# A change to a kernel

A Trainium2 kernel in raw Bass. Each change is traced through the code before it is run; then its result is given, and at the end why.

## The inputs

From the reference program:

~~~python
kernel_name = 'mk_early_fusion_d1_tok_img1024_r4_c27348'
~~~

The reference program's inputs, by name, type and shape:

~~~text
x: float32 [4, 512, 256, 4]
txt: float32 [4, 77, 256]
L0_tok_weight: float32 [256, 4]
L0_tok_weighted_sum: float32 [256, 256]
L0_attn_gate_w1: float32 [256, 64]
L0_attn_gate_b1: float32 [64]
L0_attn_gate_w2: float32 [64, 32]
L0_attn_gate_b2: float32 [32]
L0_attn_U_w: float32 [256, 32]
L0_attn_V_w: float32 [256, 32]
L0_attn_conv_w: float32 [256, 3]
L0_attn_out_w: float32 [32, 256]
L0_attn_out_b: float32 [256]
L0_ffn_rhs: float32 [256, 256]
~~~

## The kernel

This version passes the check below. Parts that the changes do not touch are left out, as marked.

~~~python
from contextlib import ExitStack
import concourse.bass as bass
from concourse import mybir
P = 128
F32 = mybir.dt.float32
F32R = mybir.dt.float32r
BF16 = mybir.dt.bfloat16
I16 = mybir.dt.int16
ALU = mybir.AluOpType
ACT = mybir.ActivationFunctionType
AX_X = mybir.AxisListType.X
LN_EPS = 1e-5
INT8_MAX = 127.0
SCALE_FLOOR = 1e-12
ROUND = 12582912.0
LOW_ZERO = 16384.0
STEP = 16
GROUP_AT = dict(
    stats=(2, 7, 14, 25, 32, 43, 53, 60),
    rstd=(0, 4, 9, 16, 23, 32, 40, 47),
    norm=(4, 13, 23, 36, 45, 60, 71, 79),
    turn=(193, 322, 433, 593, 674, 817, 1009, 1017),
    move=(6, 16, 26, 38, 50, 62, 76, 82),
    hidden=(225, 369, 465, 625, 753, 849, 1012, 1021),
    relu=(11, 20, 34, 41, 57, 65, 81, 84),
# ... lines 26 to 44 left out
ITEM_AT = dict(
# ... lines 46 to 54 left out
    lscale=(19, 20, 29, 42, 43, 48, 53, 57, 59, 65, 69, 71),
# ... lines 56 to 59 left out
    fin=(30, 34, 41, 49, 51, 52, 63, 64),
)
TXT_AT = dict(turn=289, hidden=321, gates=337, stats=4, uv=13, norm=9, move=12, relu=15,
              sigmoid=18, rstd=2)
RHS_AT = dict(turn=370, low=0, round=12, out=17, fold=24, fold_low=55, high=0, fold_high=68)
DIAG_AT = 3
WARM_AT = {1033: 1, 1036: 1, 1038: 1, 1040: 2, 1042: 2, 1044: 2, 1047: 5, 1048: 7, 1049: 2, 1050: 1, 1051:
           1, 1052: 1}
FIN_ON_DVE = 8
PLAIN = 1
BY_DMA = 3
RING = 3
X_SLOTS = 3
WARM_FIRST = 4
def early_fusion_kernel(nc, x0, x, ws, wt, txt, par, rhs, out, B, HI, T, D, ND, GH, R):
    CB = D // P
    KC = CB * ND
    L = HI + T
    PAIR = 2 * P
    HALVES = HI // PAIR
    GROUPS = B * HALVES
    ITEMS_PER_B = HALVES + 1
    ITEMS = B * ITEMS_PER_B
    TB = B * T
    assert HALVES == 2 and CB == 2 and KC == 8 and ND == 4 and GH + 2 * R == P
    C_WCAT = 0
    C_CONV = C_WCAT + CB * P
    C_OUTB = C_CONV + CB * 3
# ... lines 88 to 90 left out
    C_OUTW = C_W2 + P
    PAR = C_OUTW + D
    def item(j):
        b, i = divmod(j, ITEMS_PER_B)
        return b, i, (2 if i < HALVES else 1), (P if i < HALVES else T)
    LAST = ITEMS - ITEMS_PER_B
    TAPS_ON_PE = GROUPS - HALVES
    PLACES = max(max(places) for table in (GROUP_AT, ITEM_AT) for places in table.values()) + 1
    def groups(place, stage):
        return [g for g, at in enumerate(GROUP_AT[stage]) if at == place]
    def items(place, stage):
        return [j for j, at in enumerate(ITEM_AT[stage]) if at == place]
    RANGES = [(0, PAIR - 1), (PAIR - 1, L)]
    GLOB_RANGES = [(0, PAIR), (PAIR, L)]
    with ExitStack() as ctx:
        def sb(name, shape, dt=F32):
            return ctx.enter_context(nc.sbuf_tensor(name, shape, dt))
        def sem(name):
            return ctx.enter_context(nc.semaphore(name))
# ... lines 110 to 141 left out
        sum_txt = sb("sum_txt", [P, TB])
        csum = sb("csum", [P, 2, HI])
        glob = sb("glob", [HALVES * R, 2, PAIR + T])
        glob3 = sb("glob3", [3 * R, 2, L], F32R)
        outw3 = sb("outw3", [3 * R, D], F32R)
        stats2 = sb("stats2", [P, ITEMS, 2, 9])
        mv2 = sb("mv2", [P, ITEMS, 2, 2])
        rstd2 = sb("rstd2", [P, ITEMS, 2])
        amax = sb("amax", [P, ITEMS, 2])
        nstep = sb("nstep", [P, ITEMS, 2])
        lscale = sb("lscale", [P, ITEMS, 2])
        qmul = sb("qmul", [P, ITEMS, 2])
        xc = sb("xc", [P, 4, 2, D])
        v = sb("v", [P, 2, 2, D])
        qT = sb("qT", [P, 2, CB, PAIR], BF16)
        tmp = sb("tmp", [P, 2, 2, D])
        fin = sb("fin", [P, 4, 2, D])
        rmax = sb("rmax", [P, CB])
        rscale = sb("rscale", [P, CB])
        rinv = sb("rinv", [P, CB])
        qrhs = sb("qrhs", [P, CB, D], BF16)
        rs_row = sb("rs_row", [P, D])
        srhs_high = sb("srhs_high", [P, CB, D], F32R)
        srhs_low = sb("srhs_low", [P, CB, D], F32R)
        qT_wide = sb("qT_wide", [P, 2, CB, PAIR], F32R)
        xn_txt = tmp[0:T, :, :, :].rearrange("p n t d -> p (n t) d")
        vr = fin[:, 0, :, :]
        def bank(name):
            return ctx.enter_context(nc.psum_tensor(name, [P, 512], F32))
        h_ps = [bank(f"h_ps{n}") for n in range(4)]
        xt_ps = bank("xt_ps")
        uvg_ps = bank("uvg_ps")
        qt_ps = bank("qt_ps")
        acc_ps = bank("acc_ps")
        def h_of(g):
            return h_ps[g % 4][:, :].rearrange("p (t c) -> p t c", t=2)
        def h_item(j):
            b, i, _, _ = item(j)
            if i == HALVES and b == B - 2:
                return h_of(HALVES * b)
            if i == HALVES and b == B - 1:
                return h_of(HALVES * b - 1)
            return h_of(HALVES * b + min(i, HALVES - 1))
        def wait_fin(eng, j):
            if j < FIN_ON_DVE:
                eng.wait_ge(fin_pool, j + 1)
            else:
                eng.wait_ge(fin_dve, j - FIN_ON_DVE + 1)
        x_flat = x_sb[:, :, :, :].rearrange("p s k t -> p (s k t)")
        h2 = x_flat[:, X_SLOTS * KC * PAIR - 4 * 2 * D:].rearrange("p (n t d) -> p n t d", n=4, t=2)
        SRHS = X_SLOTS * KC * PAIR - 4 * 2 * D - CB * D
        srhs = x_flat[:, SRHS:SRHS + CB * D].rearrange("p (c d) -> p c d", c=CB)
        xt_v = xt_ps[:, :].rearrange("p (c t) -> p c t", c=CB)
        qt_v = qt_ps[:, :].rearrange("p (c t) -> p c t", c=CB)
        q16_v = qt_ps[:, 0:D].bitcast(BF16).rearrange("p (c t) -> p c t", c=CB)
        v_low = v[:, :, :, :].bitcast(BF16).rearrange("p n t (d h) -> p n t d h", h=2)
        acc_v = acc_ps[:, :].rearrange("p (t c) -> p t c", t=2)
        wcat = par_sb[:, C_WCAT:C_CONV].rearrange("p (c m) -> p c m", c=CB)
        conv_in = par_sb[:, C_CONV:C_OUTB].rearrange("p (c k) -> p c k", c=CB)
        conv = conv_minus
        outb = par_sb[:, C_OUTB:C_B1]
        b1 = par_sb[0:GH, C_B1:C_B1 + 1]
        b2 = par_sb[0:HALVES * R, C_B2:C_B2 + 1]
        w2 = par_sb[:, C_W2:C_OUTW]
        outw = par_sb[0:R, C_OUTW:PAR]
        HID, URO, VRO = slice(0, GH), slice(GH, GH + R), slice(GH + R, P)
        LOADS = [(0, 1, 2, 4, 6, KC), (0, KC // 2, KC)] + [(0, KC // 2, KC)] * (GROUPS - 2)
# ... lines 209 to 214 left out
        par_loaded = sem("par_loaded")
        rhs_loaded = sem("rhs_loaded")
        out_stored = [sem(f"out_stored{n}") for n in range(4)]
        ident_zero = sem("ident_zero")
        ident_ready = sem("ident_ready")
        ident16_ready = sem("ident16_ready")
        ones_ready = sem("ones_ready")
        edges_ready = sem("edges_ready")
        txt_cleared = sem("txt_cleared")
        eps_ready = sem("eps_ready")
        minus_ready = sem("minus_ready")
        conv_minus_ready = sem("conv_minus_ready")
        w_tok_ready = sem("w_tok_ready")
        w_high_ready = sem("w_high_ready")
        w_low_ready = sem("w_low_ready")
        high_loaded = [[sem(f"high_loaded{r}_{n}") for n in range(2)] for r in range(RING)]
        chip_high_ready = [sem(f"chip_high_ready{n}") for n in range(2)]
        chip_low_ready = [sem(f"chip_low_ready{n}") for n in range(2)]
        negated = [sem(f"negated{n}") for n in range(2)]
# ... lines 234 to 262 left out
        hid_ready = sem("hid_ready")
        us_ready = sem("us_ready")
# ... lines 265 to 280 left out
        qmul_ready = sem("qmul_ready")
        v_ready = sem("v_ready")
        qt_done = sem("qt_done")
        qT_ready = sem("qT_ready")
        acc_done = sem("acc_done")
        acc_read = sem("acc_read")
        h2_ready = sem("h2_ready")
        fin_pool = sem("fin_pool")
        fin_dve = sem("fin_dve")
        def load_x(eng, g, n):
            k = slice(LOADS[g][n], LOADS[g][n + 1])
            src = x[g - 1, :, k, :] if g else x0[k, :, :].rearrange("k p t -> p k t")
            eng.dma_start(x_sb[:, g % X_SLOTS, k, :], src).then_inc(x_loaded[g][n], 16)
        HALF_KC = [slice(0, KC // 2), slice(KC // 2, KC)]
        def turn_of(g):
            return 16 * ((g - BY_DMA) // RING + 1)
# ... lines 297 to 318 left out
        def _(pool):
            steps = [0]
            def then_wait(ins):
                steps[0] += 1
                ins.then_inc(pool_step, 1)
                pool.wait_ge(pool_step, steps[0])
# ... lines 325 to 329 left out
            def rsqrt(out_ap, var_ap, done):
                nc.gpsimd.tensor_tensor(out_ap, var_ap, exponent[0:out_ap.shape[0], 0:out_ap.shape[1]],
                                        ALU.pow).then_inc(done, 1)
            def coefficients(rows, first, n, done):
                rows, which = slice(0, rows), slice(first, first + n)
                nc.gpsimd.tensor_tensor(coef1[rows, which, :], mv1[rows, which, 0:3:2],
                                        rstd1[rows, which, :].broadcast_to([rows.stop, n, 2]),
                                        ALU.mult).then_inc(done, 1)
            def gated(g):
                b = g // HALVES
                if b >= 2:
                    pool.wait_ge(glob_high, 2 * HALVES * (b - 1))
                    pool.wait_ge(glob_low, HALVES * (b - 1))
                pool.wait_ge(gate_ready, b + 1)
                pool.wait_ge(us_ready, HALVES * (b + 1))
                nc.gpsimd.tensor_tensor(glob[:, b % 2, 0:PAIR], gate[:, b % 2, :], us[:, b % 2, :],
                                        ALU.mult).then_inc(glob_ready, 1)
                if b == 0:
                    pool.wait_ge(txt_gate, 1)
                    pool.wait_ge(txt_cleared, 1)
                pool.wait_ge(us_txt_ready, b + 1)
                nc.gpsimd.tensor_tensor(glob[:, b % 2, PAIR:PAIR + T], gate_txt[:, b * T:(b + 1) * T],
                                        us_txt[:, b % 2, :], ALU.mult).then_inc(glob_ready, 1)
            def load_high(g):
                if g == BY_DMA:
                    pool.wait_ge(x_loaded[BY_DMA - 1][-1], 16)
                if g >= PLAIN + RING:
                    pool.wait_ge(tok_done, g - RING + 1)
                for n, k in enumerate(HALF_KC):
                    nc.gpsimd.dma_start(x_high[:, g % RING, k, :], x[g - 1, :, k, :]).then_inc(high_loaded[g % RING][n],
                                                                                            16)
            def add_x(g, n):
                pool.wait_ge(negated[n], g - BY_DMA + 1)
                nc.gpsimd.dma_start(x_low[:, g % RING, HALF_KC[n], :], x[g - 1, :, HALF_KC[n], :],
                                    accum_op=ALU.add).then_inc(low_ready[g % RING][n], 16)
            for place in range(PLACES):
                for g in groups(place, "cast"):
# ... lines 367 to 383 left out
                    coefficients(P, 2 * g, 2, coef1_ready)
                for j in items(place, "rstd"):
                    _, _, nt, rows = item(j)
                    pool.wait_ge(var2_ready, j + 1)
                    rsqrt(rstd2[0:rows, j, 0:nt], mv2[0:rows, j, 0:nt, 1], rstd2_ready)
                for j in items(place, "lscale"):
                    _, _, nt, rows = item(j)
                    pool.wait_ge(qmul_ready, j + 1)
                    pool.wait_ge(rstd2_ready, j + 1)
                    nc.gpsimd.tensor_tensor(lscale[0:rows, j, 0:nt], nstep[0:rows, j, 0:nt], rstd2[0:rows, j, 0:nt],
                                            ALU.mult).then_inc(lscale_ready, 1)
                for j in items(place, "round"):
                    _, _, nt, rows = item(j)
                    pool.wait_ge(qmul_ready, j + 1)
                    if j >= 2:
                        pool.wait_ge(qt_done, j - 1)
                    for t in range(nt):
                        last = nc.gpsimd.tensor_scalar(v[0:rows, j % 2, t, :], xc[0:rows, j % 4, t, :],
                                                       qmul[0:rows, j, t:t + 1], ROUND + LOW_ZERO,
                                                       ALU.mult, ALU.add)
                    last.then_inc(v_ready, 1)
                for g in groups(place, "gated"):
                    gated(g)
                for j in items(place, "fin"):
                    if j < FIN_ON_DVE:
                        _, _, nt, rows = item(j)
                        pool.wait_ge(acc_read, j + 1)
                        pool.wait_ge(h2_ready, j + 1)
                        if j >= 4:
                            pool.wait_ge(out_stored[j % 4], 16 * (j // 4))
                        nc.gpsimd.tensor_tensor(fin[0:rows, j % 4, 0:nt, :], tmp[0:rows, j % 2, 0:nt, :],
                                                h2[0:rows, j % 4, 0:nt, :], ALU.add).then_inc(fin_pool, 1)
        @block.scalar
        def _(act):
# ... lines 418 to 423 left out
            def tap_diags():
                act.wait_ge(par_loaded, 16)
                nc.scalar.activation(conv_minus[:, :, :], conv_in, ACT.Copy, scale=-1.0).then_inc(conv_minus_ready, 1)
                act.wait_ge(conv_minus_ready, 1)
                act.wait_ge(ident_ready, 1)
                nc.scalar.activation(ident16[:, :], ident[:, :], ACT.Copy).then_inc(ident16_ready, 1)
                for c in range(CB):
                    for n, tap in enumerate((0, 2)):
                        last = nc.scalar.activation(tap_diag[:, c, n, :], ident[:, :], ACT.Copy,
                                                    scale=conv[:, c, tap:tap + 1])
                last.then_inc(diag_ready, 1)
            def split_high():
                for k in HALF_KC:
                    act.wait_ge(w_tok_ready, k.stop)
                    nc.scalar.activation(w_high[:, k, :], w_tok[:, k, :], ACT.Copy).then_inc(w_high_ready, 1)
            def chip_high(g, n):
                act.wait_ge(x_loaded[g][n], 16)
                if g - RING >= PLAIN:
                    act.wait_ge(tok_done, g - RING + 1)
                nc.scalar.activation(x_high[:, g % RING, HALF_KC[n], :], x_sb[:, g % X_SLOTS, HALF_KC[n], :],
                                     ACT.Copy).then_inc(chip_high_ready[n], 1)
            def rhs_fold_high():
                act.wait_ge(srhs_ready, 1)
                nc.scalar.activation(srhs_high[:, :, :], srhs[:, :, :], ACT.Copy).then_inc(srhs_rounded, 1)
            def negate(g, n):
                act.wait_ge(high_loaded[g % RING][n], turn_of(g))
                if g >= PLAIN + RING:
                    act.wait_ge(tok_done, g - RING + 1)
                nc.scalar.activation(x_low[:, g % RING, HALF_KC[n], :], x_high[:, g % RING, HALF_KC[n], :], ACT.Copy,
                                     scale=-1.0).then_inc(negated[n], 1)
            def txt_norm():
                act.wait_ge(txt_coef, 1)
                for b in range(B):
                    n = 2 * GROUPS + b
                    last = nc.scalar.activation(xn_txt[:, b, :], txt_sb[:, b, :], ACT.Identity,
                                                scale=coef1[0:T, n, 1:2], bias=coef1[0:T, n, 0:1])
                last.then_inc(txt_normed, 1)
            def txt_move():
                act.wait_ge(txt_turned, 1)
                for c, ps in enumerate((acc_ps, qt_ps)):
                    nc.scalar.activation(xnT[:, c, :, 1 + HI:1 + L],
                                         ps[:, 0:TB].rearrange("p (b t) -> p b t", b=B),
                                         ACT.Copy).then_inc(txt_xnT, 1)
            def txt_relu():
                act.wait_ge(txt_uvg, 1)
                act.wait_ge(par_loaded, 16)
                nc.scalar.activation(hid_txt[:, :], uvg_ps[HID, 0:TB], ACT.Relu, scale=-1.0, bias=b1).then_inc(txt_hid, 1)
            def outw_split():
                act.wait_ge(par_loaded, 16)
                for n in (0, 1):
                    nc.scalar.activation(outw3[n * R:(n + 1) * R, :], outw, ACT.Copy).then_inc(outw_high, 1)
            def txt_sigmoid():
                act.wait_ge(txt_gate_ps, 1)
                nc.scalar.activation(gate_txt[R:2 * R, :], uvg_ps[0:R, 0:TB], ACT.Sigmoid,
                                     bias=b2[0:R, :]).then_inc(txt_gate, 1)
            def put_txt(b):
                j = ITEMS_PER_B * b + HALVES
                act.wait_ge(h2_ready, j if b < B - 2 else j - 1 if b < B - 1 else LAST - 1)
                nc.scalar.activation(h_item(j)[0:T, 0, :], txt_sb[:, b, :], ACT.Copy).then_inc(txt_put, 1)
            def conv_mid(g):
                b, half = divmod(g, HALVES)
                lo, hi = RANGES[half]
                if b >= 2 and half == 0:
                    act.wait_ge(mix_done, ITEMS_PER_B * (b - 1))
                act.wait_ge(xnT_ready, g + 1)
                if half == HALVES - 1:
                    act.wait_ge(txt_xnT, 2)
                for c in range(CB):
                    nc.scalar.activation(convT[:, b % 2, c, lo:hi], xnT[:, c, b, 1 + lo:1 + hi], ACT.Identity,
                                         scale=conv[:, c, 1:2], bias=outb[:, c:c + 1]).then_inc(conv_start, 1)
            for place in range(PLACES):
                for g in groups(place, "move"):
                    b, half = divmod(g, HALVES)
                    act.wait_ge(xt_done, g + 1)
                    nc.scalar.activation(xnT[:, :, b, 1 + half * PAIR:1 + (half + 1) * PAIR], xt_v,
                                         ACT.Copy).then_inc(xnT_ready, 1)
                for g in groups(place, "relu"):
                    act.wait_ge(uvg_done, g + 1)
# ... lines 502 to 504 left out
                    nc.scalar.activation(hid[half * GH:(half + 1) * GH, b % 2, :], uvg_ps[HID, 0:PAIR], ACT.Relu,
                                         scale=-1.0, bias=b1).then_inc(hid_ready, 1)
                for g in groups(place, "sigmoid"):
                    b = g // HALVES
# ... lines 509 to 511 left out
                    nc.scalar.activation(gate[:, b % 2, :], xt_ps[0:HALVES * R, 0:PAIR], ACT.Sigmoid,
                                         bias=b2).then_inc(gate_ready, 1)
                for g in groups(place, "high"):
                    b, half = divmod(g, HALVES)
# ... lines 516 to 519 left out
                    for n in (half, 2):
                        nc.scalar.activation(glob3[n * R:(n + 1) * R, b % 2, lo:hi],
                                             glob[half * R:(half + 1) * R, b % 2, 0:hi - lo],
                                             ACT.Copy).then_inc(glob_high, 1)
                for j in items(place, "ints"):
                    _, _, nt, rows = item(j)
                    act.wait_ge(qt_done, j + 1)
                    if j >= 2:
                        act.wait_ge(acc_done, j - 1)
                    dst = qT if j < FIN_ON_DVE else qT_wide
                    nc.scalar.activation(dst[:, j % 2, :, 0:nt * rows], q16_v[:, :, 0:nt * rows].bitcast(I16),
                                         ACT.Copy, bias=-LOW_ZERO).then_inc(qT_ready, 1)
                for g in groups(place, "norm"):
                    act.wait_ge(coef1_ready, g + 1)
                    if g >= 2:
                        act.wait_ge(xt_done, g - 1)
                    for t in range(2):
                        last = nc.scalar.activation(xn[:, g % 2, t, :], h_of(g)[:, t, :], ACT.Identity,
                                                    scale=coef1[:, 2 * g + t, 1:2], bias=coef1[:, 2 * g + t, 0:1])
                    last.then_inc(xn_ready, 1)
                for j in items(place, "centre"):
                    _, _, nt, rows = item(j)
                    act.wait_ge(var2_ready, j + 1)
                    if j >= 4:
                        act.wait_ge(v_ready, j - 3)
                    for t in range(nt):
                        last = nc.scalar.activation(xc[0:rows, j % 4, t, :], h_item(j)[0:rows, t, :],
                                                    ACT.Identity, scale=-1.0, bias=mv2[0:rows, j, t, 0:1])
                    last.then_inc(xc_ready, 1)
                for j in items(place, "keep"):
                    _, _, nt, rows = item(j)
                    act.wait_ge(var2_ready, j + 1)
                    if j >= 4:
                        wait_fin(act, j - 4)
                    nc.scalar.activation(h2[0:rows, j % 4, 0:nt, :], h_item(j)[0:rows, 0:nt, :],
                                         ACT.Copy).then_inc(h2_ready, 1)
                if place == TXT_AT["norm"]:
                    txt_norm()
# ... lines 558 to 583 left out
        def _(dve):
            steps = [0]
            def then_wait(ins):
                steps[0] += 1
                ins.then_inc(dve_step, 1)
                dve.wait_ge(dve_step, steps[0])
            nc.vector.memset(ones[:, :], 1.0).then_inc(ones_ready, 1)
            nc.vector.memset(xnT[:, :, :, 0:1], 0.0)
            nc.vector.memset(xnT[:, :, :, L + 1:L + 2], 0.0).then_inc(edges_ready, 1)
            nc.vector.memset(us_txt[0:R, :, :], 0.0)
            nc.vector.memset(gate_txt[0:R, :], 0.0).then_inc(txt_cleared, 1)
            nc.vector.memset(mv1[:, :, 2:3], -1.0).then_inc(minus_ready, 1)
            nc.vector.memset(stats1[:, :, 6:8], 0.0)
            nc.vector.memset(stats2[:, :, :, 6:8], 0.0)
            nc.vector.memset(stats1[:, :, 8:9], D * LN_EPS)
            nc.vector.memset(stats2[:, :, :, 8:9], D * LN_EPS).then_inc(eps_ready, 1)
            dve.wait_ge(eps_ready, 1)
            for kc in range(KC):
                c, d = divmod(kc, ND)
                if d == 0:
                    dve.wait_ge(ws_loaded[c], 16)
                if c == 0:
                    dve.wait_ge(wt_spread, d + 1)
                nc.vector.tensor_tensor(w_tok[:, kc, :], ws_sb[:, c, :], wt_ps[d], ALU.mult).then_inc(w_tok_ready, 1)
            def statistics(stats, mv, src, nt, rows, done):
                for t in range(nt):
                    last = nc.vector.bn_stats(stats[0:rows, t, 0:6], src(t))
                then_wait(last)
                for t in range(nt):
                    last = nc.vector.bn_aggr(mv[0:rows, t, 0:2], stats[0:rows, t, :])
                last.then_inc(done, 1)
            TX = 2 * GROUPS
            def txt_stats():
                dve.wait_ge(txt_loaded, 16)
                statistics(stats1[:, TX:TX + B, :], mv1[:, TX:TX + B, :], lambda b: txt_sb[:, b, :], B, T, txt_var)
            def split_low():
                for n, k in enumerate(HALF_KC):
                    dve.wait_ge(w_high_ready, n + 1)
                    nc.vector.tensor_tensor(w_low[:, k, :], w_tok[:, k, :], w_high[:, k, :].bitcast(F32),
                                            ALU.subtract).then_inc(w_low_ready, 1)
            def chip_low(g, n):
                dve.wait_ge(chip_high_ready[n], g - PLAIN + 1)
                nc.vector.tensor_tensor(x_low[:, g % RING, HALF_KC[n], :], x_sb[:, g % X_SLOTS, HALF_KC[n], :],
                                        x_high[:, g % RING, HALF_KC[n], :].bitcast(F32),
                                        ALU.subtract).then_inc(chip_low_ready[n], 1)
            def rhs_round():
                dve.wait_ge(rhs_loaded, 16)
                then_wait(nc.vector.tensor_reduce(rmax[:, :], rhs_sb[:, :, :], AX_X, ALU.max,
                                                  apply_absolute_value=True))
                then_wait(nc.vector.tensor_scalar(rscale[:, :], rmax[:, :], SCALE_FLOOR, 1.0 / INT8_MAX,
                                                  ALU.max, ALU.mult))
                then_wait(nc.vector.reciprocal(rinv[:, :], rscale[:, :]))
                for c in range(CB):
                    last = nc.vector.tensor_scalar(vr[:, c, :], rhs_sb[:, c, :], rinv[:, c:c + 1], ROUND, ALU.mult,
                                                   ALU.add)
                last.then_inc(rhs_rounded, 1)
            def outw_low():
                dve.wait_ge(outw_high, 2)
                nc.vector.tensor_tensor(outw3[2 * R:3 * R, :], outw, outw3[0:R, :].bitcast(F32), ALU.subtract)
            def txt_uv_out():
                dve.wait_ge(txt_uvg, 1)
                nc.vector.tensor_copy(u_txt[VRO, :], uvg_ps[URO, 0:TB])
                for b in range(B):
                    at = slice(b * T, (b + 1) * T)
                    last = nc.vector.tensor_tensor_scan(sum_txt[VRO, at], ones[VRO, 0:T], uvg_ps[VRO, at], 0.0,
                                                        ALU.mult, ALU.add)
                last.then_inc(txt_uv, 1)
            def rhs_out():
                dve.wait_ge(rhs_turned, 1)
                nc.vector.tensor_scalar(qrhs[:, :, :], qt_v, -ROUND, None, ALU.add)
                nc.vector.tensor_scalar(rs_row[:, :], acc_ps[:, 0:D], -1.0, None,
                                        ALU.mult).then_inc(rhs_ready, 1)
            def rhs_fold():
                dve.wait_ge(rhs_ready, 1)
                for c in range(CB):
                    last = nc.vector.tensor_tensor(srhs[:, c, :], qrhs[:, c, :], rs_row[:, :], ALU.mult)
                last.then_inc(srhs_ready, 1)
            def rhs_fold_low():
                dve.wait_ge(srhs_rounded, 1)
                nc.vector.tensor_tensor(srhs_low[:, :, :], srhs[:, :, :], srhs_high[:, :, :].bitcast(F32),
                                        ALU.subtract).then_inc(srhs_split, 1)
            def scan(b, start, n, vsrc):
                first = csum[VRO, b % 2, start - 1:start] if start else 0.0
                then_wait(nc.vector.tensor_tensor_scan(csum[VRO, b % 2, start:start + n], ones[VRO, 0:n], vsrc,
                                                       first, ALU.mult, ALU.add))
            def conv_tap(g, tap):
                b, half = divmod(g, HALVES)
                lo, hi = RANGES[half]
                for c in range(CB):
                    if tap == 0:
                        dve.wait_ge(conv_start, CB * g + c + 1)
                    else:
                        dve.wait_ge(conv_tap0, CB * g + c + 1)
                    nc.vector.scalar_tensor_tensor(
                        out=convT[:, b % 2, c, lo:hi], in0=xnT[:, c, b, lo + tap:hi + tap],
                        scalar=conv[:, c, tap:tap + 1], in1=convT[:, b % 2, c, lo:hi],
                        op0=ALU.mult, op1=ALU.add).then_inc(conv_tap0 if tap == 0 else conv_ready, 1)
            for place in range(PLACES):
                for g in groups(place, "stats"):
                    dve.wait_ge(tok_done, g + 1)
                    statistics(stats1[:, 2 * g:2 * g + 2, :], mv1[:, 2 * g:2 * g + 2, :],
                               lambda t: h_of(g)[:, t, :], 2, P, var1_ready)
                for j in items(place, "stats"):
                    _, _, nt, rows = item(j)
                    dve.wait_ge(mix_done, j + 1)
                    statistics(stats2[:, j, :, :], mv2[:, j, :, :], lambda t: h_item(j)[0:rows, t, :], nt, rows,
                               var2_ready)
                for g in groups(place, "low"):
                    b, half = divmod(g, HALVES)
                    lo, hi = GLOB_RANGES[half]
                    if g == 0:
                        outw_low()
                    dve.wait_ge(glob_high, 2 * g + 1)
                    own, other = slice(half * R, (half + 1) * R), slice((1 - half) * R, (2 - half) * R)
                    nc.vector.tensor_tensor(glob3[other, b % 2, lo:hi], glob[own, b % 2, 0:hi - lo],
                                            glob3[own, b % 2, lo:hi].bitcast(F32), ALU.subtract).then_inc(glob_low, 1)
                for j in items(place, "scale"):
                    _, _, nt, rows = item(j)
                    a, am, qm = (z[0:rows, j, 0:nt] for z in (amax, nstep, qmul))
                    dve.wait_ge(xc_ready, j + 1)
                    then_wait(nc.vector.tensor_reduce(a, xc[0:rows, j % 4, 0:nt, :], AX_X, ALU.max,
                                                      apply_absolute_value=True))
                    then_wait(nc.vector.tensor_scalar(am, a, SCALE_FLOOR * LN_EPS ** 0.5, -1.0 / INT8_MAX,
                                                      ALU.max, ALU.mult))
                    nc.vector.reciprocal(qm, am).then_inc(qmul_ready, 1)
                for g in groups(place, "sums"):
                    b, half = divmod(g, HALVES)
                    dve.wait_ge(uvg_done, g + 1)
                    scan(b, half * PAIR, PAIR, uvg_ps[VRO, 0:PAIR])
                    if b >= 2:
                        dve.wait_ge(glob_ready, 2 * (b - 2) + half + 1)
                    nc.vector.tensor_tensor(us[half * R:(half + 1) * R, b % 2, :], uvg_ps[URO, 0:PAIR],
                                            csum[VRO, b % 2, half * PAIR:(half + 1) * PAIR],
                                            ALU.mult).then_inc(us_ready, 1)
                    if half == HALVES - 1:
                        nc.vector.scalar_tensor_tensor(out=us_txt[R:2 * R, b % 2, :], in0=sum_txt[VRO, b * T:(b + 1) * T],
                                                       scalar=csum[VRO, b % 2, HI - 1:HI],
                                                       in1=u_txt[VRO, b * T:(b + 1) * T], op0=ALU.add,
                                                       op1=ALU.mult).then_inc(us_txt_ready, 1)
                for j in items(place, "out"):
                    _, _, nt, rows = item(j)
                    dve.wait_ge(lscale_ready, j + 1)
                    dve.wait_ge(acc_done, j + 1)
                    if j >= FIN_ON_DVE:
                        dve.wait_ge(h2_ready, j + 1)
                        dve.wait_ge(out_stored[j % 4], 16 * (j // 4))
                        for t in range(nt):
                            last = nc.vector.scalar_tensor_tensor(out=fin[0:rows, j % 4, t, :],
                                                                  in0=acc_v[0:rows, t, :],
                                                                  scalar=lscale[0:rows, j, t:t + 1],
                                                                  in1=h2[0:rows, j % 4, t, :], op0=ALU.mult,
                                                                  op1=ALU.add)
                        last.then_inc(fin_dve, 1)
                        continue
                    if j >= 2:
                        wait_fin(dve, j - 2)
                    for t in range(nt):
                        last = nc.vector.scalar_tensor_tensor(out=tmp[0:rows, j % 2, t, :],
                                                              in0=acc_v[0:rows, t, :],
                                                              scalar=lscale[0:rows, j, t:t + 1],
                                                              in1=rs_row[0:rows, :], op0=ALU.mult, op1=ALU.mult)
                    last.then_inc(acc_read, 1)
                for g in groups(place, "tap0"):
                    if g < TAPS_ON_PE:
                        conv_tap(g, 0)
                for g in groups(place, "tap2"):
                    if g < TAPS_ON_PE:
                        conv_tap(g, 2)
# ... lines 752 to 770 left out
        def _(pe):
            def tok(g, kc):
# ... lines 773 to 776 left out
                if g >= 4 and kc == 0:
                    b, half = divmod(g - 4, HALVES)
                    pe.wait_ge(h2_ready, ITEMS_PER_B * b + (half + 1 if half < HALVES - 1 else half + 2))
                if g < PLAIN:
                    for t in range(2):
# ... lines 782 to 805 left out
            def txt_turn():
                pe.wait_ge(ident_ready, 1)
                pe.wait_ge(txt_normed, 1)
                for c, ps in enumerate((acc_ps, qt_ps)):
                    for b in range(B):
                        last = nc.tensor.transpose(ps[:, b * T:(b + 1) * T], xn_txt[:, b, c * P:(c + 1) * P],
                                                   ident[0:T, 0:T])
                last.then_inc(txt_turned, 1)
            def txt_hidden():
                pe.wait_ge(txt_xnT, 2)
                pe.wait_ge(us_ready, 1)
                pe.wait_ge(hid_ready, 1)
                for c in range(CB):
                    last = nc.tensor.matmul(uvg_ps[:, 0:TB].rearrange("p (b t) -> p b t", b=B), wcat[:, c, :],
                                            xnT[:, c, :, 1 + HI:1 + L], start=(c == 0), stop=(c == CB - 1))
                last.then_inc(txt_uvg, 1)
            def txt_gates():
                pe.wait_ge(txt_hid, 1)
                nc.tensor.matmul(uvg_ps[0:R, 0:TB], w2[0:GH, 0:R], hid_txt[:, :], start=True, stop=True).then_inc(txt_gate_ps, 1)
            def rhs_turn():
                pe.wait_ge(rhs_rounded, 1)
                pe.wait_ge(txt_xnT, 2)
                for ci in range(CB):
                    for co in range(CB):
                        nc.tensor.transpose(qt_v[:, ci, co * P:(co + 1) * P], vr[:, co, ci * P:(ci + 1) * P],
                                            ident[:, :])
                for co in range(CB):
                    last = nc.tensor.transpose(acc_ps[:, co * P:(co + 1) * P],
                                               rscale[:, co:co + 1].broadcast_to([P, P]), ident[:, :])
                last.then_inc(rhs_turned, 1)
            def turn(g):
                pe.wait_ge(xn_ready, g + 1)
                if g >= 1:
                    pe.wait_ge(xnT_ready, g)
                    pe.wait_ge(gate_ready, g // HALVES)
                for c in range(CB):
                    for t in range(2):
                        last = nc.tensor.transpose(xt_v[:, c, t * P:(t + 1) * P],
                                                   xn[:, g % 2, t, c * P:(c + 1) * P], ident[:, :])
                last.then_inc(xt_done, 1)
            def hidden(g):
# ... lines 847 to 850 left out
                else:
                    pe.wait_ge(us_ready, g)
                    pe.wait_ge(hid_ready, g)
                if g == 1:
                    pe.wait_ge(txt_uv, 1)
# ... lines 856 to 861 left out
            def gates(g):
                b = g // HALVES
                pe.wait_ge(hid_ready, HALVES * (b + 1))
                nc.tensor.matmul(xt_ps[:, 0:PAIR], w2, hid[:, b % 2, :], start=True,
                                 stop=True).then_inc(gate_done, 1)
            def local(j):
                b, i, nt, rows = item(j)
                taps_here = HALVES * b >= TAPS_ON_PE
                if taps_here:
                    pe.wait_ge(conv_start, CB * GROUPS)
                    pe.wait_ge(diag_ready, 1)
                else:
# ... lines 874 to 886 left out
            def mix(j):
                b, i, nt, rows = item(j)
                pe.wait_ge(glob_high, 2 * (HALVES * b + min(i + 1, HALVES)))
                pe.wait_ge(glob_low, HALVES * b + min(i + 1, HALVES))
                for t in range(nt):
                    at = i * PAIR + t * P
                    last = nc.tensor.matmul(h_item(j)[0:rows, t, :], glob3[:, b % 2, at:at + rows], outw3[:, :],
                                            start=False, stop=True, skip_group_check=True)
                last.then_inc(mix_done, 1)
            def q_turn(j):
                _, _, nt, rows = item(j)
                pe.wait_ge(v_ready, j + 1)
                if j == 0:
                    pe.wait_ge(rhs_ready, 1)
                    pe.wait_ge(ident16_ready, 1)
                else:
                    pe.wait_ge(qT_ready, j)
                for c in range(CB):
                    for t in range(nt):
                        last = nc.tensor.transpose(q16_v[:, c, t * P:t * P + rows],
                                                   v_low[0:rows, j % 2, t, c * P:(c + 1) * P, 0],
                                                   ident16[0:rows, 0:rows])
                last.then_inc(qt_done, 1)
            def ffn(j):
                _, _, nt, rows = item(j)
                pe.wait_ge(qT_ready, j + 1)
                if j > FIN_ON_DVE:
                    pe.wait_ge(fin_dve, j - FIN_ON_DVE)
                elif j >= 1:
                    pe.wait_ge(acc_read, j)
                for t in range(nt):
                    at = slice(t * P, t * P + rows)
                    for c in range(CB):
                        if j < FIN_ON_DVE:
                            last = nc.tensor.matmul(acc_v[0:rows, t, :], qT[:, j % 2, c, at], qrhs[:, c, :],
                                                    start=(t == 0 and c == 0), stop=(c == CB - 1), skip_group_check=True)
                        else:
                            pe.wait_ge(srhs_split, 1)
                            for n, part in enumerate((srhs_high, srhs_low)):
                                last = nc.tensor.matmul(acc_v[0:rows, t, :], qT_wide[:, j % 2, c, at], part[:, c, :],
                                                        start=(t == 0 and c == 0 and n == 0),
                                                        stop=(c == CB - 1 and n == 1), skip_group_check=True)
                last.then_inc(acc_done, 1)
            def keep_warm(out_ap, n):
                for _ in range(n):
                    nc.tensor.matmul(out_ap, ones[:, 0:P], ones[:, 0:P], start=True, stop=True)
            pe.wait_ge(ones_ready, 1)
            keep_warm(acc_ps[:, 0:P], WARM_FIRST)
            pe.wait_ge(ident_ready, 1)
# ... lines 936 to 942 left out
            for place in range(PLACES):
# ... lines 944 to 946 left out
                if place in WARM_AT:
                    pe.wait_ge(xnT_ready, GROUPS)
                    keep_warm(xt_ps[:, 0:P], WARM_AT[place])
                if place == TXT_AT["turn"]:
# ... lines 951 to 971 left out
def kernel(x, txt, L0_tok_weight, L0_tok_weighted_sum, L0_attn_gate_w1, L0_attn_gate_b1, L0_attn_gate_w2,
# ... lines 973 to 978 left out
    B, HI, I, ND = x.shape
    T, D = txt.shape[1:]
    GH, R = L0_attn_gate_w2.shape
    G, CB = B * HI // 256, I // P
    xl = f(x.reshape(G, 256, CB, P, ND).transpose(0, 3, 2, 4, 1).reshape(G, P, CB * ND, 256))
    def by_block(a):
        return f(a.reshape(a.shape[0] // P, P, -1).transpose(1, 0, 2))
# ... lines 986 to 991 left out
    for a in (f(L0_attn_gate_b1)[:, None], np.tile(f(L0_attn_gate_b2), 2)[:, None], gate_w2, f(L0_attn_out_w)):
        rows = np.zeros((P, a.shape[1]), a.dtype)
# ... lines 994 to 1005 left out
    args = [nc.dram_tensor(f"{n}_dram", a.shape, mybir.dt.from_np(a.dtype), kind="ExternalInput").ap()
            for n, a in arrays.items()]
    out = nc.dram_tensor("out_dram", (B, HI + T, D), F32, kind="ExternalOutput").ap()
# ... lines 1009 to 1012 left out
~~~

## The check

Each version is built for the chip and then run in the instruction-level simulator with its race detector on. The run must end, and the outputs must be finite and agree with the reference within bounds. A version can fail by a data race, a semaphore race, a deadlock, NaN or inf, wrong values, a read of memory that it has not written, or a refusal by the build. The simulator fills memory that was never written with NaN and refuses most reads of bytes that still belong to an earlier tile.

## Change 1, to the kernel above

~~~diff
--- before.py
+++ after.py
@@ -13,7 +13,6 @@
 INT8_MAX = 127.0
 SCALE_FLOOR = 1e-12
 ROUND = 12582912.0
-LOW_ZERO = 16384.0
 STEP = 16
 GROUP_AT = dict(
     stats=(2, 7, 14, 25, 32, 43, 53, 60),
@@ -66,6 +65,7 @@
 WARM_AT = {1033: 1, 1036: 1, 1038: 1, 1040: 2, 1042: 2, 1044: 2, 1047: 5, 1048: 7, 1049: 2, 1050: 1, 1051:
            1, 1052: 1}
 FIN_ON_DVE = 8
+ACC_TWO = 7
 PLAIN = 1
 BY_DMA = 3
 RING = 3
@@ -148,11 +148,10 @@
         mv2 = sb("mv2", [P, ITEMS, 2, 2])
         rstd2 = sb("rstd2", [P, ITEMS, 2])
         amax = sb("amax", [P, ITEMS, 2])
-        nstep = sb("nstep", [P, ITEMS, 2])
         lscale = sb("lscale", [P, ITEMS, 2])
         qmul = sb("qmul", [P, ITEMS, 2])
-        xc = sb("xc", [P, 4, 2, D])
-        v = sb("v", [P, 2, 2, D])
+        xc = sb("xc", [P, 4, 2, D + 1])
+        v = sb("v", [P, 2, 2, D], I16)
         qT = sb("qT", [P, 2, CB, PAIR], BF16)
         tmp = sb("tmp", [P, 2, 2, D])
         fin = sb("fin", [P, 4, 2, D])
@@ -182,6 +181,8 @@
             if i == HALVES and b == B - 1:
                 return h_of(HALVES * b - 1)
             return h_of(HALVES * b + min(i, HALVES - 1))
+        def acc_of(j):
+            return acc_v[(j - ACC_TWO + 1) % 2 if j >= ACC_TWO else 0]
         def wait_fin(eng, j):
             if j < FIN_ON_DVE:
                 eng.wait_ge(fin_pool, j + 1)
@@ -193,9 +194,9 @@
         srhs = x_flat[:, SRHS:SRHS + CB * D].rearrange("p (c d) -> p c d", c=CB)
         xt_v = xt_ps[:, :].rearrange("p (c t) -> p c t", c=CB)
         qt_v = qt_ps[:, :].rearrange("p (c t) -> p c t", c=CB)
-        q16_v = qt_ps[:, 0:D].bitcast(BF16).rearrange("p (c t) -> p c t", c=CB)
-        v_low = v[:, :, :, :].bitcast(BF16).rearrange("p n t (d h) -> p n t d h", h=2)
-        acc_v = acc_ps[:, :].rearrange("p (t c) -> p t c", t=2)
+        q16_v = qt_ps[:, :].bitcast(BF16).rearrange("p (n c t) -> p n c t", n=2, c=CB)
+        v16 = v[:, :, :, :].bitcast(BF16)
+        acc_v = [ps[:, :].rearrange("p (t c) -> p t c", t=2) for ps in (acc_ps, uvg_ps)]
         wcat = par_sb[:, C_WCAT:C_CONV].rearrange("p (c m) -> p c m", c=CB)
         conv_in = par_sb[:, C_CONV:C_OUTB].rearrange("p (c k) -> p c k", c=CB)
         conv = conv_minus
@@ -221,6 +222,7 @@
         ones_ready = sem("ones_ready")
         edges_ready = sem("edges_ready")
         txt_cleared = sem("txt_cleared")
+        floor_ready = sem("floor_ready")
         eps_ready = sem("eps_ready")
         minus_ready = sem("minus_ready")
         conv_minus_ready = sem("conv_minus_ready")
@@ -390,7 +392,7 @@
                     _, _, nt, rows = item(j)
                     pool.wait_ge(qmul_ready, j + 1)
                     pool.wait_ge(rstd2_ready, j + 1)
-                    nc.gpsimd.tensor_tensor(lscale[0:rows, j, 0:nt], nstep[0:rows, j, 0:nt], rstd2[0:rows, j, 0:nt],
+                    nc.gpsimd.tensor_tensor(lscale[0:rows, j, 0:nt], amax[0:rows, j, 0:nt], rstd2[0:rows, j, 0:nt],
                                             ALU.mult).then_inc(lscale_ready, 1)
                 for j in items(place, "round"):
                     _, _, nt, rows = item(j)
@@ -398,9 +400,8 @@
                     if j >= 2:
                         pool.wait_ge(qt_done, j - 1)
                     for t in range(nt):
-                        last = nc.gpsimd.tensor_scalar(v[0:rows, j % 2, t, :], xc[0:rows, j % 4, t, :],
-                                                       qmul[0:rows, j, t:t + 1], ROUND + LOW_ZERO,
-                                                       ALU.mult, ALU.add)
+                        last = nc.gpsimd.tensor_scalar(v[0:rows, j % 2, t, :], xc[0:rows, j % 4, t, 0:D],
+                                                       qmul[0:rows, j, t:t + 1], INT8_MAX, ALU.mult, ALU.mult)
                     last.then_inc(v_ready, 1)
                 for g in groups(place, "gated"):
                     gated(g)
@@ -527,8 +528,8 @@
                     if j >= 2:
                         act.wait_ge(acc_done, j - 1)
                     dst = qT if j < FIN_ON_DVE else qT_wide
-                    nc.scalar.activation(dst[:, j % 2, :, 0:nt * rows], q16_v[:, :, 0:nt * rows].bitcast(I16),
-                                         ACT.Copy, bias=-LOW_ZERO).then_inc(qT_ready, 1)
+                    nc.scalar.activation(dst[:, j % 2, :, 0:nt * rows], q16_v[:, j % 2, :, 0:nt * rows].bitcast(I16),
+                                         ACT.Copy).then_inc(qT_ready, 1)
                 for g in groups(place, "norm"):
                     act.wait_ge(coef1_ready, g + 1)
                     if g >= 2:
@@ -543,7 +544,7 @@
                     if j >= 4:
                         act.wait_ge(v_ready, j - 3)
                     for t in range(nt):
-                        last = nc.scalar.activation(xc[0:rows, j % 4, t, :], h_item(j)[0:rows, t, :],
+                        last = nc.scalar.activation(xc[0:rows, j % 4, t, 0:D], h_item(j)[0:rows, t, :],
                                                     ACT.Identity, scale=-1.0, bias=mv2[0:rows, j, t, 0:1])
                     last.then_inc(xc_ready, 1)
                 for j in items(place, "keep"):
@@ -592,6 +593,7 @@
             nc.vector.memset(xnT[:, :, :, L + 1:L + 2], 0.0).then_inc(edges_ready, 1)
             nc.vector.memset(us_txt[0:R, :, :], 0.0)
             nc.vector.memset(gate_txt[0:R, :], 0.0).then_inc(txt_cleared, 1)
+            nc.vector.memset(xc[:, :, :, D:D + 1], SCALE_FLOOR * LN_EPS ** 0.5).then_inc(floor_ready, 1)
             nc.vector.memset(mv1[:, :, 2:3], -1.0).then_inc(minus_ready, 1)
             nc.vector.memset(stats1[:, :, 6:8], 0.0)
             nc.vector.memset(stats2[:, :, :, 6:8], 0.0)
@@ -651,7 +653,7 @@
             def rhs_out():
                 dve.wait_ge(rhs_turned, 1)
                 nc.vector.tensor_scalar(qrhs[:, :, :], qt_v, -ROUND, None, ALU.add)
-                nc.vector.tensor_scalar(rs_row[:, :], acc_ps[:, 0:D], -1.0, None,
+                nc.vector.tensor_scalar(rs_row[:, :], acc_ps[:, 0:D], -1.0 / INT8_MAX, None,
                                         ALU.mult).then_inc(rhs_ready, 1)
             def rhs_fold():
                 dve.wait_ge(rhs_ready, 1)
@@ -699,13 +701,13 @@
                                             glob3[own, b % 2, lo:hi].bitcast(F32), ALU.subtract).then_inc(glob_low, 1)
                 for j in items(place, "scale"):
                     _, _, nt, rows = item(j)
-                    a, am, qm = (z[0:rows, j, 0:nt] for z in (amax, nstep, qmul))
+                    a, qm = (z[0:rows, j, 0:nt] for z in (amax, qmul))
+                    if j == 0:
+                        dve.wait_ge(floor_ready, 1)
                     dve.wait_ge(xc_ready, j + 1)
                     then_wait(nc.vector.tensor_reduce(a, xc[0:rows, j % 4, 0:nt, :], AX_X, ALU.max,
                                                       apply_absolute_value=True))
-                    then_wait(nc.vector.tensor_scalar(am, a, SCALE_FLOOR * LN_EPS ** 0.5, -1.0 / INT8_MAX,
-                                                      ALU.max, ALU.mult))
-                    nc.vector.reciprocal(qm, am).then_inc(qmul_ready, 1)
+                    nc.vector.reciprocal(qm, a).then_inc(qmul_ready, 1)
                 for g in groups(place, "sums"):
                     b, half = divmod(g, HALVES)
                     dve.wait_ge(uvg_done, g + 1)
@@ -729,7 +731,7 @@
                         dve.wait_ge(out_stored[j % 4], 16 * (j // 4))
                         for t in range(nt):
                             last = nc.vector.scalar_tensor_tensor(out=fin[0:rows, j % 4, t, :],
-                                                                  in0=acc_v[0:rows, t, :],
+                                                                  in0=acc_of(j)[0:rows, t, :],
                                                                   scalar=lscale[0:rows, j, t:t + 1],
                                                                   in1=h2[0:rows, j % 4, t, :], op0=ALU.mult,
                                                                   op1=ALU.add)
@@ -739,7 +741,7 @@
                         wait_fin(dve, j - 2)
                     for t in range(nt):
                         last = nc.vector.scalar_tensor_tensor(out=tmp[0:rows, j % 2, t, :],
-                                                              in0=acc_v[0:rows, t, :],
+                                                              in0=acc_of(j)[0:rows, t, :],
                                                               scalar=lscale[0:rows, j, t:t + 1],
                                                               in1=rs_row[0:rows, :], op0=ALU.mult, op1=ALU.mult)
                     last.then_inc(acc_read, 1)
@@ -899,31 +901,36 @@
                 if j == 0:
                     pe.wait_ge(rhs_ready, 1)
                     pe.wait_ge(ident16_ready, 1)
-                else:
-                    pe.wait_ge(qT_ready, j)
+                if j >= 2:
+                    pe.wait_ge(qT_ready, j - 1)
                 for c in range(CB):
                     for t in range(nt):
-                        last = nc.tensor.transpose(q16_v[:, c, t * P:t * P + rows],
-                                                   v_low[0:rows, j % 2, t, c * P:(c + 1) * P, 0],
+                        last = nc.tensor.transpose(q16_v[:, j % 2, c, t * P:t * P + rows],
+                                                   v16[0:rows, j % 2, t, c * P:(c + 1) * P],
                                                    ident16[0:rows, 0:rows])
                 last.then_inc(qt_done, 1)
             def ffn(j):
                 _, _, nt, rows = item(j)
                 pe.wait_ge(qT_ready, j + 1)
-                if j > FIN_ON_DVE:
-                    pe.wait_ge(fin_dve, j - FIN_ON_DVE)
+                if j == ACC_TWO:
+                    pe.wait_ge(us_ready, GROUPS)
+                    pe.wait_ge(hid_ready, GROUPS)
                 elif j >= 1:
-                    pe.wait_ge(acc_read, j)
+                    read = j - 1 if j > ACC_TWO else j
+                    if read > FIN_ON_DVE:
+                        pe.wait_ge(fin_dve, read - FIN_ON_DVE)
+                    else:
+                        pe.wait_ge(acc_read, read)
                 for t in range(nt):
                     at = slice(t * P, t * P + rows)
                     for c in range(CB):
                         if j < FIN_ON_DVE:
-                            last = nc.tensor.matmul(acc_v[0:rows, t, :], qT[:, j % 2, c, at], qrhs[:, c, :],
+                            last = nc.tensor.matmul(acc_of(j)[0:rows, t, :], qT[:, j % 2, c, at], qrhs[:, c, :],
                                                     start=(t == 0 and c == 0), stop=(c == CB - 1), skip_group_check=True)
                         else:
                             pe.wait_ge(srhs_split, 1)
                             for n, part in enumerate((srhs_high, srhs_low)):
-                                last = nc.tensor.matmul(acc_v[0:rows, t, :], qT_wide[:, j % 2, c, at], part[:, c, :],
+                                last = nc.tensor.matmul(acc_of(j)[0:rows, t, :], qT_wide[:, j % 2, c, at], part[:, c, :],
                                                         start=(t == 0 and c == 0 and n == 0),
                                                         stop=(c == CB - 1 and n == 1), skip_group_check=True)
                 last.then_inc(acc_done, 1)
~~~

### Trace

1. The diff in order.
 - `LOW_ZERO` goes; `ACC_TWO = 7` arrives.
 - `nstep` goes. `xc` gains a column D. `v` becomes I16 of the same element count.
 - `acc_of(j)` picks `acc_v[0]` (bank `acc_ps`) or `acc_v[1]` (bank `uvg_ps`).
 - `q16_v` gets two slots over the whole of `qt_ps`; `v16` views `v` as BF16.
 - `floor_ready` is added.
 - Pool: `lscale` reads `amax`; `round` multiplies twice and writes I16.
 - ACT: `ints` reads slot `j % 2` with no bias; `centre` writes columns 0:D.
 - DVE: a memset of column D, `rs_row` scaled by `-1.0 / INT8_MAX`, a shorter `scale`, and `acc_of` in `out`.
 - PE: `q_turn` waits for `qT_ready` at `j - 1` and uses slot `j % 2`; `ffn` has new waits and `acc_of`.

2. Sizes. `ITEM_AT["lscale"]` has 12 entries and each printed group stage has 8, so ITEMS = 12, GROUPS = 8, B = 4. `rhs_turn` packs CB = 2 blocks per operand, so D = 256. `xc` grows by 4*2*4 = 32 bytes per partition and `v` shrinks from 4096 to 2048. Space is no question.

3. Does the sign and scale algebra still hold? Formerly `xc = mean - x`, `qmul = -127/a`, so the integer was q = (x-mean)*127/a. With `lscale = -a*rstd/127` and `rs_row = -rs`, the product is q*a*rstd*rs/127. Now `qmul = 1/a`, so the integer is -q. With `lscale = a*rstd` and `rs_row = -rs/127`, the product is again q*a*rstd*rs/127. For j >= 8, `srhs = qrhs * rs_row` carries the same factor once. The scale is consistent on both paths.

4. Is the floor kept? Column D holds `SCALE_FLOOR * LN_EPS ** 0.5`, about 3.2e-15, in all 4 slots and both t. The reduce reads `xc[0:rows, j % 4, 0:nt, :]`, 257 columns. `centre` writes `0:D` only, so the constant survives. `dve.wait_ge(floor_ready, 1)` precedes the first reduce, and `1/3.2e-15` is finite. For text items nt = 1, and t = 0 also has its column. This closes.

5. Who orders `amax` for Pool? `then_wait` holds DVE until the reduce completes, then the reciprocal increments `qmul_ready`. Pool's `lscale` waits `qmul_ready >= j + 1`. The removed `then_wait` guarded only `nstep`, which nothing printed reads now. The order holds.

6. `acc_of`: j = 0..6 use `acc_ps`, 7 uses `uvg_ps`, 8 `acc_ps`, 9 `uvg_ps`, 10 `acc_ps`, 11 `uvg_ps`.
 - j = 7 waits `us_ready` 8 and `hid_ready` 8. The scan of group 7 is complete through `then_wait`, `us` is the later DVE read, and relu is the ACT read.
 - j = 8: read = 7, `acc_read >= 7`, so item 6 has left `acc_ps`.
 - j = 9: read = 8, not above 8, `acc_read >= 8`: item 7 has left `uvg_ps`.
 - j = 10: read = 9, `fin_dve >= 1`: item 8 has left.
 - j = 11: read = 10, `fin_dve >= 2`: item 9 has left.
 The counts are exact, and `acc_read` ends at 8, so no wait is out of reach. Whether `hidden(7)` (place 1021) stands ahead of `ffn(7)` on PE depends on a left-out table.

7. `v` slots. Pool's round j waits `qt_done >= j - 1`, so item j-2 has been turned before `v[j % 2]` is rewritten. `centre` j >= 4 waits `v_ready >= j - 3`, so item j-4 is consumed. Both hold with the new dtype. The I16 write takes xc*qmul*127, within about ±127, which fits. The rounding of Pool's fp32-to-int16 store is not stated by the Trainium skill.

8. `qt_ps` slots. `qt_ps[:, :]` as BF16 is 1024 elements, split into n = 2, c = 2, t = 256: slot 0 is bytes 0 to 1023, slot 1 bytes 1024 to 2047. `q_turn(2)` waits `qT_ready >= 1`, so item 0 was read out of slot 0; `q_turn(11)` waits 10, so item 9 was read. By bytes this is ordered. `q_turn(1)` overwrites what `rhs_out` read, and `q_turn(0)` already waited for `rhs_ready` on the same queue.

9. Are the slots also safe by bank? Both lie in one 2 KiB bank on all four quadrants. `q_turn(1)` has no `qT_ready` wait, so PE may write slot 1 while ACT's `ints` for item 0 reads slot 0. The Trainium skill's PSUM page states that disjoint columns of one bank and quadrant still collide between TensorE and ScalarE. The previous `pe.wait_ge(qT_ready, j)` excluded that. If `ffn(j-1)`, which waits `qT_ready >= j`, stands before `q_turn(j)` on PE, the overlap is excluded; the order of those calls and their places is left out. So this is a possible fault that the printed lines leave open.

10. What bits does the transpose carry? Before, Pool formed `ROUND + LOW_ZERO + q`. 12582912 is 0x4B400000, so the low half was 0x4000 + q, from 0x3F81 to 0x407F: ordinary finite BF16 values. The ACT read subtracted 16384. Without `LOW_ZERO` the low half would have been q itself, so the bias served only to choose the bit pattern.

11. Now `v16 = v[...].bitcast(BF16)` shows q itself. For q = 5 this is 0x0005, a subnormal. For q = -1 it is 0xFFFF; for q = -127 it is 0xFF81. Both have exponent 0xFF and a nonzero mantissa, so every q from -127 to -1 is a BF16 NaN. `xc` is centred over each row, so negative entries occur in every ordinary row, from item 0 on.

12. Does the NaN pattern do harm? `nc.tensor.transpose(q16_v[:, j % 2, c, ...], v16[...], ident16[...])` takes BF16 operands and writes a BF16 result. The Trainium skill's PSUM page says a transpose writes the input dtype uncast, which favours bits passing unchanged, after which the I16 view would recover q. It does not say how NaN patterns pass through. If the transpose is evaluated as data times identity, NaN times 0 spoils the whole row. If it moves bits exactly, the PSUM result as BF16 is still NaN, and the check counts NaN found on the way. Either reading meets NaN at `q_turn(0)`; only a bit move with no inspection of that intermediate escapes.

13. The other operands: `tensor_scalar` with a [P,1] scalar and an immediate, ALU.mult twice, is legal on Pool with SBUF operands. Each transpose row run has unit step and starts on an even element, so 2-byte pairs fall on aligned words (T is taken as even). ACT reads 2-byte elements in PSUM, which is allowed. No build refusal appears.

14. Weighing. The algebra, the floor, `amax` and the accumulator counts hold. Among the places that stay open are the shared `qt_ps` bank, which depends on hidden issue order, and the NaN bit patterns, present for negative quantised values on every schedule. The latter is met first, at item 0's transpose. The forecast is NaN on the way, with a pass remaining possible if transposes move raw bits unchecked and PE order separates the bank accesses.

Verdict before the run: it produces NaN or inf (chance of passing: 36 in 100).

### Result

The version failed with a data race.

~~~text
PsumBankConflict: PSUM bank conflict (core 0): PE WRITE(qt_ps) and the earlier Activation READ(qt_ps) both use PSUM bank 6, partitions 0-31, and nothing orders them: the earlier instruction is Activation instruction #89 and engine PE is only synchronized with Activation instructions through #84.
Prior Instruction I-497 : ACT Activation wait:S[acc_done]>=1 out=[dt.bfloat16@qT_set:[[1024, 128], [256, 2], [1, 77]]] in=[dt.int16@qt_ps_set:[[1024, 128], [256, 2], [1, 77]], 0, 1, 0] func=ActivationFunctionType.Copy  update:S[qT_ready]++1
Current Instruction I-1521 :  PE Matmult wait:S[qT_ready]>=2 out=[dt.bfloat16@qt_ps_set+512:[[1024, 128], [1, 128]]] in=[dt.bfloat16@ident16_set:[[128, 128], [1, 128]], dt.bfloat16@v_set+512:[[1024, 128], [1, 128]]] start_tensor_calc=True stop_tensor_calc=True is_transpose=True tile_size=(128, 128) tile_position=(0, 0) 
~~~

## Trying a fix

Step 9 found it, on later items. The read waiting `acc_done>=1` is `ints` of item 2; the write at `qt_ps_set+512` waiting `qT_ready>=2` is `q_turn(3)`. PE knows Activation only through #84, not #89. With every bank already named, the wait is raised to `j`.

~~~diff
--- before.py
+++ after.py
@@ -902,6 +902,6 @@
                     pe.wait_ge(rhs_ready, 1)
                     pe.wait_ge(ident16_ready, 1)
-                if j >= 2:
-                    pe.wait_ge(qT_ready, j - 1)
+                else:
+                    pe.wait_ge(qT_ready, j)
                 for c in range(CB):
                     for t in range(nt):
~~~

Waiting for `qT_ready` at `j` orders every `q_turn(j)` after `ints` of item `j - 1`, so the two slots never meet across engines. The kernel before the change had this wait with the same tables, so a deadlock from it is unlikely. The int16 rounding, the BF16 NaN patterns and the second accumulator's place among the left-out calls may still hide a fault, but items 0 to 2 seem to have been turned without complaint. Chance of passing: 77 in 100.

The patched version passed the check.

The pass confirms that `pe.wait_ge(qT_ready, j)` orders the pair; every later turn gets the same wait. The patch cures the fault and keeps the int16 values, the floor column and the second accumulator. It gives up the overlap of `q_turn(j)` with `ints` of item `j - 1`, so the two slots of `q16_v` no longer serve a purpose. The patched version was not run on a chip.

## Why change 1 failed

The deciding rule is that two engines must be ordered per bank and quadrant, not per address; the Trainium skill's PSUM page states it. Before the change, the wait for `qT_ready` at `j` kept each turn behind the previous item's read. Two slots in one bank need that order as much as one slot does. An `ffn(j-1)` queued ahead of `q_turn(j)` would give it too; the message shows that for `q_turn(3)` nothing did.

A chip would be exposed too: if the accesses overlap, that page reports `PSUM_COLLISION`, status 1004 and wrong data for a colliding read. Not run on a chip.

The trace in hindsight. Step 9 held the cause, with the right rule and the lost wait, and took items 0 and 1 as its example. Step 14 ranked it below NaN. Yet two slots behind `pe.wait_ge(qT_ready, j - 1)` gain nothing unless `q_turn(j)` runs ahead of `ffn(j-1)`, which itself waits for `qT_ready` at `j`. That purpose made the overlap likely.

Step 12 went wrong in applying "the check counts NaN found on the way" to the BF16 bit patterns that this transpose moves. The page it cited says that a transpose writes its input dtype uncast, and ACT reads the result as I16. The patched version keeps the `v16` transpose and the `.bitcast(I16)` read and passes, so the simulator accepts these patterns. The claim that either reading meets NaN at `q_turn(0)`, and the forecast of step 14, fall with it. How a chip carries NaN patterns through a transpose was not run.

Step 13 took T as even; the message shows 77. By the PSUM page the unpaired last slot zeroes the half-word after it, column 77 of the block, which `0:nt * rows` never reads, so no harm follows.

Step 6 left open whether `hidden(7)` stands ahead of `ffn(7)`. The pass settles it: `ffn(7)` waits for all 8 counts of `us_ready`, and the eighth waits for `uvg_done` at 8, so the opposite order would have deadlocked. That `hidden(7)` raises this last count of `uvg_done` is inferred, since those lines are left out.

To carry over. When a PSUM buffer is split into slots and a wait between two engines that access it is relaxed, check whether the slots share a bank and quadrant. If they do, disjoint bytes do not replace the wait; some other wait must then order the two accesses.
